# A change to a kernel

A Trainium2 kernel in raw Bass. Each change is traced through the code before it is run; then its result is given, and at the end why.

## The inputs

From the reference program:

~~~python
kernel_name = 'mk_flamingo_gated_d2_seqx_r4_b79a64'
~~~

The reference program's inputs, by name, type and shape:

~~~text
x: float32 [2, 512, 512]
ctx_1024: float32 [2, 1024, 256]
mask_BxS2_bf1: bool [2, 1024]
g_xattn: float32 [2]
g_ffn: float32 [2]
L0_xattn_Wq: float32 [512, 2048]
L0_xattn_Wk: float32 [256, 1024]
L0_xattn_Wv: float32 [256, 1024]
L0_xattn_Wo: float32 [2048, 512]
L0_ffn_ln_w: float32 [512]
L0_ffn_ff_ln_w: float32 [512]
L0_ffn_wq: float32 [512, 2048]
L0_ffn_wk: float32 [512, 512]
L0_ffn_wv: float32 [512, 512]
L0_ffn_wo: float32 [2048, 512]
L0_ffn_wg: float32 [512, 16]
L0_ffn_w1: float32 [16, 512, 512]
L0_ffn_w3: float32 [16, 512, 512]
L0_ffn_w2: float32 [16, 512, 512]
L1_xattn_Wq: float32 [512, 512]
L1_xattn_bq: float32 [512]
L1_xattn_Wk: float32 [256, 512]
L1_xattn_bk: float32 [512]
L1_xattn_Wv: float32 [256, 512]
L1_xattn_bv: float32 [512]
L1_xattn_Wkv_dca: float32 [256, 1024]
L1_xattn_bkv_dca: float32 [1024]
L1_xattn_qn_w: float32 [32]
L1_xattn_qn_b: float32 [32]
L1_xattn_kn_w: float32 [32]
L1_xattn_kn_b: float32 [32]
L1_xattn_kn_dca_w: float32 [32]
L1_xattn_kn_dca_b: float32 [32]
L1_xattn_Wo: float32 [512, 512]
L1_xattn_bo: float32 [512]
L1_ffn_w1: float32 [2048, 512]
L1_ffn_b1: float32 [2048]
L1_ffn_w2: float32 [512, 2048]
L1_ffn_b2: float32 [512]
~~~

## The kernel

This version passes the check below. Parts that the changes do not touch are left out, as marked.

~~~python
from contextlib import ExitStack
import numpy as np
import concourse.bass as bass
from concourse import mybir
P = 128
BANK = 512
F32 = mybir.dt.float32
F32R = mybir.dt.float32r
BF16 = mybir.dt.bfloat16
U8 = mybir.dt.uint8
I32 = mybir.dt.int32
ALU = mybir.AluOpType
ACT = mybir.ActivationFunctionType
AX = mybir.AxisListType
B, S, D = 2, 512, 512
S2, DV = 1024, 256
T = B * S
NT = T // P
QT = S // P
KC = D // P
# ... lines 21 to 26 left out
        self.total = len(plan)
# ... lines 28 to 36 left out
def program(nc, a, out):
    ctx = ExitStack()
    with ctx:
        def sem(name):
            return ctx.enter_context(nc.semaphore(name))
        def keep(name, shape, dt=F32):
            return ctx.enter_context(nc.sbuf_tensor(name, shape, dt))
        pairs = [ctx.enter_context(nc.psum_tensor(f"pair{i}", [P, 2 * BANK], F32)) for i in range(4)]
        banks = [pairs[i // 2][:, (i % 2) * BANK:(i % 2 + 1) * BANK] for i in range(8)]
        x = keep("x", [P, NT * D])
        hslot = keep("hslot", [P, 2 * D])
        ident = keep("ident", [P, P])
# ... lines 49 to 51 left out
        stats = keep("stats", [P, NT * 6])
        mv = keep("mv", [P, NT * 2])
        std = keep("std", [P, NT])
        rstd = keep("rstd", [P, NT])
        eps = keep("eps", [P, 2])
        scrap = keep("scrap", [P, 64])
        nw = keep("nw", [P, 6])
        part = keep("part", [P, 2])
        x3 = x[:, :].rearrange("p (t d) -> p t d", t=NT)
        s_const, s_x, s_gate, s_eps, s_out = sem("s_const"), sem("s_x"), sem("s_gate"), sem("s_eps"), sem("s_out")
        s_tgate, s_idr = sem("s_tgate"), sem("s_idr")
        programs = {"SP": [], "ACT": [], "PE": [], "DVE": [], "POOL": []}
        s_stat, s_mv, s_std, s_rstd = [sem(f"ln_{n}") for n in ("stat", "mv", "std", "rstd")]
        def statistics(n, before, more=0):
# ... lines 66 to 108 left out
            programs["PE"].append(tensor)
# ... lines 110 to 129 left out
        def sb(name, shape, dt=F32):
            return phase.enter_context(nc.sbuf_tensor(name, shape, dt))
# ... lines 132 to 138 left out
        def transpose_context(n, ctxT3, cslot, before=None):
# ... lines 140 to 166 left out
            programs["PE"].append(tensor)
# ... lines 168 to 225 left out
            def turns(engine, body):
                body(0, 0, "first")
                with engine.Fori(0, NKV - 1) as g:
                    body(g, 1, "")
                    body(g + 1, 0, "")
                body(NKV - 1, 1, "last")
                body(NKV, 0, "after")
# ... lines 233 to 236 left out
                def load(g):
                    c1, c2 = (slice(g * HD, (g + 1) * HD), slice(g * GW, (g + 1) * GW)) if isinstance(g, int) else (
                        bass.ds(g * HD, HD), bass.ds(g * GW, GW))
                    for name, cols, dst in (("Wk", c1, wk), ("Wq", c2, wq), ("Wv", c1, wv)):
                        sp.dma_start(dst[:, :, :], a[f"L0_xattn_{name}"].rearrange("(c p) n -> p c n", p=P)[:, :, cols]).then_inc(s_w, 16)
# ... lines 242 to 282 left out
                    def reciprocal(n):
                        if n < 0 and not before:
                            dve.memset(scrap[:, 8 + n % 2:9 + n % 2], 0.0)
                            return
                        dve.wait_ge(s_ex, NS * h + n + 1)
                        col = slice(n % NS, n % NS + 1)
                        dve.reciprocal(rtotal[:, col], total[:, col]).then_inc(s_rt, 1)
# ... lines 290 to 477 left out
            programs["PE"].append(tensor)
# ... lines 479 to 570 left out
            programs["PE"].append(tensor)
# ... lines 572 to 641 left out
            def turns(engine, body):
                body(0, 0, "first")
                with engine.Fori(0, NKV - 1) as g:
                    body(g, 1, "")
                    body(g + 1, 0, "")
                body(NKV - 1, 1, "last")
                body(NKV, 0, "after")
# ... lines 649 to 651 left out
                def load(g):
                    c1, c2 = (slice(g * HD, (g + 1) * HD), slice(g * GW, (g + 1) * GW)) if isinstance(g, int) else (
                        bass.ds(g * HD, HD), bass.ds(g * GW, GW))
                    for name, cols, dst in (("wq", c2, slice(0, GW)), ("wk", c1, slice(GW, GW + HD)), ("wv", c1, slice(GW + HD, PW))):
                        sp.dma_start(wraw[:, :, dst], a[f"L0_ffn_{name}"].rearrange("(c p) n -> p c n", p=P)[:, :, cols]).then_inc(s_w, 16)
# ... lines 657 to 707 left out
                    def reciprocal(n):
                        if n < 0 and not before:
                            dve.memset(scrap[:, 16 + n % 2:17 + n % 2], 0.0)
                            return
                        dve.wait_ge(s_ex, NS * h + n + 1)
                        col = slice(n % RING, n % RING + 1)
                        dve.reciprocal(rtotal[:, col], total[:, col]).then_inc(s_rt, 1)
# ... lines 715 to 988 left out
            programs["PE"].append(tensor)
# ... lines 990 to 993 left out
        NE, TOPK, HID = 16, 4, 512
        HC = HID // P
# ... lines 996 to 1009 left out
        ZHD, ZHPG, ZNG = 32, 4, 4
        ZNH = ZHPG * ZNG
        ZDCA = 16
        ZNK = S2 // P
        zk = nc.dram_tensor("z_k", (2, ZNG, P, B * S2), F32, kind="Internal").ap()
        zq = nc.dram_tensor("z_q", (2, ZNG, P, T), F32, kind="Internal").ap()
        zv = nc.dram_tensor("z_v", (ZNG, B, P, ZNK, ZNG // 2 * 6 * ZHD), F32, kind="Internal").ap()
# ... lines 1017 to 1024 left out
        s_pj, s_add, s_wh, s_wi = attention_sems[12:]
        PJ0, ADD0, WH0, WI0 = attention_counts[12:]
# ... lines 1027 to 1032 left out
            def step(ins):
                state["done"] += 1
                ins.then_inc(s_dx, 1)
                dve.wait_ge(s_dx, state["base"] + state["done"])
# ... lines 1037 to 1045 left out
        def key_values(stage):
            HD, HPG, NG, NH, DCA, NK = ZHD, ZHPG, ZNG, ZNH, ZDCA, ZNK
# ... lines 1048 to 1064 left out
            with ExitStack() as first_use:
                def fu(name, shape, dt=F32):
                    return first_use.enter_context(nc.sbuf_tensor(name, shape, dt))
# ... lines 1068 to 1077 left out
            PJ, FT = banks[2:6], banks[6:8]
# ... lines 1079 to 1360 left out
                kv_steps("PE", pe, "turned")
# ... lines 1362 to 1365 left out
                kv_steps("PE", pe, "picked")
# ... lines 1367 to 1372 left out
                    kv_steps("PE", pe, place)
# ... lines 1374 to 1376 left out
                def step(ins):
                    nonlocal steps
                    steps += 1
                    ins.then_inc(s_ch, 1)
                    dve.wait_ge(s_ch, steps)
# ... lines 1382 to 1434 left out
            programs["PE"].append(tensor)
# ... lines 1436 to 1442 left out
        def experts():
            NH = T // BANK
# ... lines 1445 to 1455 left out
            with ExitStack() as few_only:
                rows = few_only.enter_context(nc.sbuf_tensor("e_rows", [P, CT, D], F32))
# ... lines 1458 to 1478 left out
            def load(sp, n, e, kind):
                if not isinstance(e, int):
                    src = a[f"L0_ffn_{kind}"][bass.ds(e, 1), :, :].rearrange("e (c p) n -> p (e c) n", p=P)
                else:
                    src = a[f"L0_ffn_{kind}"][e].rearrange("(c p) n -> p c n", p=P)
                sp.dma_start(raw[n % 2][:, :, :], src).then_inc(s_in[n % 2], 16)
# ... lines 1485 to 1487 left out
                def body(i, s, last):
                    e = i * 2 + s
                    for k, kind in enumerate(("w2", "w1", "w3")):
                        if last and k:
                            continue
                        sp.wait_ge(s_lo, 3 * e + k + 1)
                        load(sp, 3 * s + k, e + (1 if k else 0), kind)
# ... lines 1495 to 1534 left out
                def body(i, s, last):
                    e = i * 2 + s
                    low(pool, w2, 3 * e + 3, s)
                    if not last:
                        low(pool, w1[1 - s], 3 * e + 4, (3 * s + 1) % 2)
                        low(pool, w3[1 - s], 3 * e + 5, (3 * s + 2) % 2)
# ... lines 1541 to 1609 left out
                def body(i, s, last):
                    e = i * 2 + s
                    for k, kind in enumerate(("w2", "w1", "w3")):
                        if not (last and k):
                            if k < 2:
                                sp.wait_ge(s_lo, 2 * e + k + 1)
                            else:
                                sp.wait_ge(s_lo2, e + 1)
                            load(sp, 3 * s + k, e + (1 if k else 0), kind)
# ... lines 1619 to 1861 left out
            programs["PE"].append(either(every_tensor, few_tensor))
            return s_back, s_freed
        s_back, s_freed = experts()
# ... lines 1865 to 1870 stand in the diff
            MAIN = S2 - DCA
            HALF = S // 2
            LAG, RING = 3, 4
            STACK = 3 * HD
            PAIR = HPG // 2
            NU = HPG * QT
            TURNS = B * NG
            SLOTS = 4
            KVU, KVO, KVL = B + NC_T, 2 * (B + NC_T), NC_T
            STEPS = NT + TLAG + 2
            most = sb("z_most", [P, RING, 2])
            total = sb("z_total", [P, RING, 2])
            rtotal = sb("z_rtotal", [P, RING, 2])
            carry = sb("z_carry", [P, RING])
            with ExitStack() as back:
                def bb(name, shape, dt=F32):
                    return back.enter_context(nc.sbuf_tensor(name, shape, dt))
# ... lines 1888 to 1891 left out
            with ExitStack() as front:
                def fb(name, shape, dt=F32):
                    return front.enter_context(nc.sbuf_tensor(name, shape, dt))
# ... lines 1895 to 1900 left out
                wmean = fb("z_qwmean", [P, (KC + 1) * NH])
                var, dev, rdev = [fb(f"z_q{n}", [P, NT * NH]) for n in ("var", "dev", "rdev")]
                wqraw = fb("z_wqraw", [P, KC, D])
                wq = [fb(f"z_wq{i}", [P, KC, D], F32R) for i in range(2)]
# ... lines 1905 to 1918 left out
            PJ, FT, XT = banks[0:4], banks[4:6], banks[6:8]
# ... lines 1920 to 1942 left out
            def load_keys(sp, j, b):
                for k, x in enumerate((0, 0, 1)):
                    src = zk[x, j, :, b * S2:(b + 1) * S2] if isinstance(j, int) else zk[x, bass.ds(j, 1), :, b * S2:(b + 1) * S2].rearrange("o p t -> (o p) t")
                    sp.dma_start(kS[b][k * HD:(k + 1) * HD, :, :].bitcast(F32), src.rearrange("(h d) t -> d h t", d=HD)).then_inc(s_ld[b], 16)
            def load_queries(sp, j, b):
                for k, x in enumerate((0, 1, 0)):
                    src = zq[x, j, :, b * S:(b + 1) * S] if isinstance(j, int) else zq[x, bass.ds(j, 1), :, b * S:(b + 1) * S].rearrange("o p t -> (o p) t")
                    sp.dma_start(qS[b][k * HD:(k + 1) * HD, :, :].bitcast(F32), src.rearrange("(h d) t -> d h t", d=HD)).then_inc(s_ld[b], 16)
            def load_values(sp, j, b):
                src = zv[j, b] if isinstance(j, int) else zv[bass.ds(j, 1), b, :, :, :].rearrange("o p k d -> (o p) k d")
                sp.dma_start(vS[b][:, :, :, :].rearrange("p k i d -> p k (i d)").bitcast(F32), src).then_inc(s_ld[b], 16)
            def load_out(sp, j):
                for i in range(PAIR):
                    for h in range(2):
                        first = (i * 2 + h) * HD
                        src = a["L1_xattn_Wo"][(slice(first, first + HD) if isinstance(j, int) else bass.ds(j * GW + first, HD)), :]
# ... lines 1959 to 1966 stand in the diff
                        sp.wait_ge(s_ov, OV0 + PAIR * (B * j + b + 1))
# ... lines 1968 to 1973 stand in the diff
                dve.wait_ge(s_wi, WI0 + 48)
                centre(wqraw[:, :, :].rearrange("p c (h d) -> p (c h) d", d=HD), wmean[:, 0:KC * NH], s_cw)
                dve.wait_ge(s_const, CONST0 + KV_CONSTS + 32)
                centre(head_columns(bq[:, :]), wmean[:, KC * NH:], None)
                dve.tensor_scalar(tbo[:, :], tbo[:, :], tgate[:, 1:2], None, ALU.mult).then_inc(s_cw, 1)
            CW0, WH1, XL0 = 1 + VC + 1, 8, B
            def inner_add(dve, k):
                for t in range(k * QT, (k + 1) * QT):
                    if t == k * QT:
                        dve.wait_ge(s_back[k], 16)
                    dve.scalar_tensor_tensor(x3[:, t, :], y3[:, t, :], tgate[:, 2:3], x3[:, t, :], ALU.mult, ALU.add).then_inc(s_x1, 1)
            def inner_half(dve, k):
                tiles = range(k * QT, (k + 1) * QT)
# ... lines 1987 to 1992 left out
            def inner_root(act, k):
                act.wait_ge(s_mv, 2 * NT + (k + 1) * QT)
                act.activation(std[:, k * QT:(k + 1) * QT], mv[:, :].rearrange("p (t k) -> p t k", k=2)[:, k * QT:(k + 1) * QT, 1], ACT.Sqrt,
                               bias=eps[:, 0:1]).then_inc(s_std, 1)
# ... lines 1997 to 2094 left out
            def front_tensor(pe):
                for s in range(STEPS):
# ... lines 2097 to 2106 left out
                    if 0 <= u < NT:
# ... lines 2108 to 2116 left out
                        mm.then_inc(s_pj, 1)
                    u = s - TLAG - 1
                    if 0 <= u < NT:
                        pe.wait_ge(s_nrm, KVU + u + 1)
                        if u >= 2:
                            pe.wait_ge(s_fh, KVU + u - 1)
                        for j in range(NG):
                            mm = pe.transpose(FT[u % 2][:, j * P:(j + 1) * P],
# ... lines 2125 to 2130 stand in the diff
                with engine.Fori(0, NG - 1) as g:
# ... lines 2132 to 2137 stand in the diff
                def body(g, b, part):
                    h, before, own = B * g + b, part != "first", part != "after"
                    def reciprocal(n):
                        dve.wait_ge(s_ex, EX0 + 2 * (NU * h + n + 1))
                        dve.reciprocal(rtotal[:, n % RING, :], total[:, n % RING, :]).then_inc(s_rt, 1)
                    def low(n):
                        q = n % QT
                        for i in range(2):
                            dve.wait_ge(s_th, TH0 + 2 * (NU * h + n) + i + 1)
                            k = slice(i * NK // 2, (i + 1) * NK // 2)
                            cols = slice(q * P, (q + 1) * P)
                            dve.tensor_tensor(pT[1][:, k, cols], TR[i][:, :].rearrange("p (k n) -> p k n", n=P),
# ... lines 2150 to 2155 stand in the diff
                            dve.tensor_reduce(most[:, w, 1:2], SC[n % 2][:, MAIN:], AX.X, ALU.max, negate=True).then_inc(s_sm, 1)
                        if own if n >= 1 else before:
                            reciprocal(n - 1)
                        if own if n >= LAG else before:
                            low(n - LAG)
                        t = n - OUT_AT
                        if before and 0 <= t < QT:
# ... lines 2163 to 2169 stand in the diff
                    def high(n):
                        q = n % QT
                        for i in range(2):
                            act.wait_ge(s_tr, TR0 + 2 * (NU * h + n) + i + 1)
                            act.activation(pT[0][:, i * NK // 2:(i + 1) * NK // 2, q * P:(q + 1) * P],
                                           TR[i][:, :].rearrange("p (k n) -> p k n", n=P), ACT.Copy).then_inc(s_th, 1)
                    def outputs(i, count):
                        act.wait_ge(s_ov, OV0 + count)
                        act.activation(oT[:, i, :], banks[i][:, :], ACT.Copy).then_inc(s_oa, 1)
                    for n in range(NU):
                        w = n % RING
                        if own if n >= LAG else before:
                            high(n - LAG)
                        if own:
                            act.wait_ge(s_sm, SM0 + NU * h + n + 1)
# ... lines 2185 to 2195 stand in the diff
                        return
                    h = B * g + b
                    for n in range(NU):
                        w = n % RING
                        pool.wait_ge(s_rt, RT0 + NU * h + n + 1)
                        pool.tensor_tensor(carry[:, w:w + 1], rtotal[:, w, 0:1], rtotal[:, w, 0:1], ALU.mult)
# ... lines 2202 to 2208 stand in the diff
                    def transposes(n):
                        pe.wait_ge(s_pn, PN0 + 2 * (NU * h + n + 1))
                        for i in range(2):
                            pe.wait_ge(s_tl, TL0 + 2 * (NU * h + n - 1) + i + 1)
                            for k in range(NK // 2):
                                kk = i * NK // 2 + k
                                mm = pe.transpose(TR[i][:, k * P:(k + 1) * P], p[n % RING][:, kk * P:(kk + 1) * P], ident[:, :])
                            mm.then_inc(s_tr, 1)
                    def values(m):
                        turn, bv, gv = (h, b, g) if m >= 0 else (h - 1, 1 - b, g if b else g - 1)
# ... lines 2219 to 2244 left out
                    for n in range(NU):
# ... lines 2246 to 2257 left out
                        if n % 2 and (own if n >= LAG + 2 else before):
                            values((n - LAG - 2) // 2)
                pe.wait_ge(s_fh, KVU + NT)
                turns(pe, body)
            programs["DVE"].append(centre_vector)
            programs["ACT"].append(front_scalar)
            programs["SP"] += [front_sync, back_sync]
            programs["DVE"] += [front_vector, back_vector]
# ... lines 2266 to 2273 stand in the diff
            HID = 2048
            HC = HID // P
            HB = HID // BANK
            LEAST = 1e-5
# ... lines 2278 to 2398 stand in the diff
                    m = (g - GROUPS) * 2
                    dst, src = w2T[:, m:m + 2, :], src.rearrange("p (m d) -> p m d", m=2)
                if g % 2:
# ... lines 2402 to 2422 stand in the diff
                    s = t % 2
                    act.wait_ge(s_rh, t + 1)
                    if t >= 2:
                        act.wait_ge(s_th, t - 1)
                    act.activation(hq[s][:, :], h[s][:, :], ACT.Copy, bias=-MAGIC).then_inc(s_qh, 1)
                def norm_turned(t):
                    s = t % 2
                    act.wait_ge(s_th, t + 1)
                    if t >= 2:
                        act.wait_ge(s_m1, 2 * (t - 1))
                    act.activation(uT[s][:, :], TRU, ACT.Copy).then_inc(s_eh, 1)
                    act.activation(hqT[s][:, :, :], TRH[:, 0:KC * P].rearrange("p (c n) -> p c n", c=KC), ACT.Copy).then_inc(s_eh, 1)
                def gelu(t):
                    s = t % 2
                    for j in range(2):
                        act.wait_ge(s_m1, 2 * t + j + 1)
                        act.activation(z[s][:, j * 2 * BANK:(j + 1) * 2 * BANK], HID2[j][:, :], ACT.Gelu,
                                       scale=unscale[:, t:t + 1]).then_inc(s_g, 1)
                def hidden_round(t):
# ... lines 2442 to 2445 left out
                    act.activation(zq[s][:, :], z[s][:, :], ACT.Copy, bias=-MAGIC).then_inc(s_qz, 1)
                def hidden_turned(t):
                    s = t % 2
                    for j in range(2):
                        act.wait_ge(s_tz, 2 * t + j + 1)
                        if t >= 2:
# ... lines 2452 to 2461 stand in the diff
                    if t + 1 < NT:
                        gelu(t + 1)
                    if t + 2 < NT:
                        norm_turned(t + 2)
                    hidden_turned(t)
# ... lines 2467 to 2490 stand in the diff
                    if t:
                        pe.wait_ge(s_eh, 2 * t)
                    pe.transpose(TRU, u[s][:, :].bitcast(F32), ident[:, :])
                    for c in range(KC):
                        mm = pe.transpose(TRH[:, c * P:(c + 1) * P], hq[s][:, c * P:(c + 1) * P], identb[:, :])
                    mm.then_inc(s_th, 1)
                def hidden(t):
                    s = t % 2
                    pe.wait_ge(s_eh, 2 * (t + 1))
                    for k in range(HB):
                        if t and k % 2 == 0:
                            pe.wait_ge(s_g, 2 * (t - 1) + k // 2 + 1)
                        cols = slice(k * BANK, (k + 1) * BANK)
                        pe.matmul(HID_B[k][:, :], uT[s][:, :], brows[:, cols], start=True, stop=False)
                        for c in range(KC):
                            mm = pe.matmul(HID_B[k][:, :], hqT[s][:, c, :], w1T[:, c, cols], start=False, stop=(c == KC - 1))
                        if k % 2:
                            mm.then_inc(s_m1, 1)
                def hidden_turn(t):
                    s = t % 2
                    pe.wait_ge(s_qz, t + 1)
                    for j in range(2):
                        if t:
                            pe.wait_ge(s_ez, 2 * (t - 1) + j + 1)
                        for k in range(8):
                            m = j * 8 + k
                            mm = pe.transpose(TRZ[j][:, k * P:(k + 1) * P], zq[s][:, m * P:(m + 1) * P], identb[:, :])
                        mm.then_inc(s_tz, 1)
                def output(t):
                    s = t % 2
                    if t:
                        pe.wait_ge(s_x2, t)
                    for m in range(HC):
                        if m % 8 == 0:
# ... lines 2525 to 2536 stand in the diff
                        hidden(t + 2)
# ... lines 2538 to 2545 stand in the diff
            programs["PE"].append(tensor)
        bit_ffn()
        phase.close()
        block = ctx.enter_context(nc.Block())
# ... lines 2550 to 2569 left out
def constants():
# ... lines 2571 to 2577 left out
    part = np.stack([np.arange(P) < P - 16, np.arange(P) >= P - 16], axis=1).astype(np.float32)
# ... lines 2579 to 2604 left out
~~~

## The check

Each version is built for the chip and then run in the instruction-level simulator with its race detector on. The run must end, and the outputs must be finite and agree with the reference within bounds. A version can fail by a data race, a semaphore race, a deadlock, NaN or inf, wrong values, a read of memory that it has not written, or a refusal by the build. The simulator fills memory that was never written with NaN and refuses most reads of bytes that still belong to an earlier tile. The race detector takes semaphore waits and drains, with what follows from them, as order. Queue order serves between TensorE's matmuls and transposes, except in the row-tile case below; on another engine it does not order a compute instruction's write after an earlier compute instruction's read, whatever the distance. It also counts as data races, when nothing orders them, two engines on one PSUM bank and 32-partition quadrant, reads included; two matmuls from different row tiles of one tiling mode into one bank and quadrant; and two Pool instructions in which different Q7 cores both read or both write the same 16 partitions, the cores being counted from each operand's start partition. A wait on an engine's compute instruction covers its earlier compute instructions. Most reads of SBUF or PSUM bytes last written under another tensor's name are refused, padding included.

## Change 1, to the kernel above

~~~diff
--- before.py
+++ after.py
@@ -1865,6 +1865,7 @@
         s_x1 = sem("s_x1")
         phase.close()
         phase = ExitStack()
+        ffn = {}
         def cross_attention_1():
             HD, HPG, NG, NH, DCA, NK = ZHD, ZHPG, ZNG, ZNH, ZDCA, ZNK
             GW = HPG * HD
@@ -1959,8 +1960,10 @@
                         for n in range(2):
                             sp.dma_start(wo[(2 * h + n) * HD:(2 * h + n + 1) * HD, i, :], src).then_inc(s_wo, 16)
             def back_sync(sp):
-                with sp.Fori(0, NG - 1) as j:
+                sp.wait_ge(s_pj, PJ0 + KVO + NT)
+                for j in range(NG - 1):
                     for b in range(B):
+                        ffn["loads"](sp, B * j + b)
                         sp.wait_ge(s_sc, SC0 + NU * (B * j + b + 1))
                         load_queries(sp, j + 1, b)
                         load_keys(sp, j + 1, b)
@@ -1968,6 +1971,8 @@
                         load_values(sp, j + 1, b)
                     sp.wait_ge(s_wd, WD0 + QT * (B * j + B))
                     load_out(sp, j + 1)
+                for h in range(B * (NG - 1), TURNS):
+                    ffn["loads"](sp, h)
             def centre_vector(dve):
                 state, step, centre = centring(dve)
                 state["base"] = kv["centring"]["done"]
@@ -2125,6 +2130,7 @@
                                               kt[u % 4][:, j * HPG:(j + 1) * HPG, :].rearrange("p h d -> p (h d)"), ident[:, :])
                         mm.then_inc(s_ft, 1)
             OUT_AT = LAG + 2
+            MEAN_AT = 42
             assert LAG % 2 and OUT_AT + QT <= LAG + 2 + NU // 2
             def turns(engine, body):
                 body(0, 0, "first")
@@ -2132,6 +2138,10 @@
                     body(g, 1, "")
                     body(g + 1, 0, "")
                 body(NG - 1, 1, "last")
+                body(NG, 0, "after")
+            def every_turn(engine, body):
+                for h in range(TURNS):
+                    body(h // B, h % B, "first" if h == 0 else "last" if h == TURNS - 1 else "")
                 body(NG, 0, "after")
             def back_vector(dve):
                 dve.wait_ge(s_tb, NT)
@@ -2150,6 +2160,12 @@
                                               pT[0][:, k, cols].bitcast(F32), ALU.subtract).then_inc(s_tl, 1)
                     for n in range(NU):
                         w = n % RING
+                        if own and h * NU + n == MEAN_AT:
+                            ffn["means"](dve)
+                        if part == "last" and n == NU - 4:
+                            ffn["statistics"](dve, 0)
+                        if part == "after" and n == 4:
+                            ffn["first norms"](dve)
                         if own:
                             dve.wait_ge(s_sc, SC0 + NU * h + n + 1)
                             dve.tensor_reduce(most[:, w, 0:1], SC[n % 2][:, 0:MAIN], AX.X, ALU.max, negate=True)
@@ -2163,7 +2179,7 @@
                             dve.wait_ge(s_w, QT * (h - 1) + t + 1)
                             xt = x3[:, (1 - b) * QT + t, :]
                             dve.scalar_tensor_tensor(xt, banks[1][:, :], tgate[:, 1:2], xt, ALU.mult, ALU.add).then_inc(s_wd, 1)
-                turns(dve, body)
+                every_turn(dve, body)
             def back_scalar(act):
                 def body(g, b, part):
                     h, before, own = B * g + b, part != "first", part != "after"
@@ -2185,11 +2201,15 @@
                             for k, cols in enumerate((slice(0, MAIN), slice(MAIN, S2))):
                                 act.activation(p[w][:, cols], SC[n % 2][:, cols], ACT.Exp,
                                                bias=most[:, w, k:k + 1], accum_out=total[:, w, k:k + 1]).then_inc(s_ex, 1)
+                        if own:
+                            ffn["magnitudes"](act, h * NU + n)
+                        if part == "after" and n == LAG:
+                            ffn["root"](act, 0)
                         if before and n == OUT_AT - 1:
                             outputs(1, PAIR * h)
                         if own and n == OUT_AT - 1 + NU // 2:
                             outputs(0, PAIR * h + 1)
-                turns(act, body)
+                every_turn(act, body)
             def back_gpsimd(pool):
                 def body(g, b, part):
                     if part == "after":
@@ -2202,7 +2222,8 @@
                         for k, cols in enumerate((slice(0, MAIN), slice(MAIN, S2))):
                             pool.tensor_scalar(p[w][:, cols], p[w][:, cols], rtotal[:, w, k:k + 1], 1.0,
                                                ALU.mult, ALU.mult).then_inc(s_pn, 1)
-                turns(pool, body)
+                        ffn["weights"](pool, h * NU + n)
+                every_turn(pool, body)
             def back_tensor(pe):
                 def body(g, b, part):
                     h, before, own = B * g + b, part != "first", part != "after"
@@ -2266,8 +2287,8 @@
             programs["ACT"] += [front_scalar_tiles, back_scalar]
             programs["POOL"] += [front_gpsimd, back_gpsimd]
             programs["PE"] += [front_tensor, back_tensor]
-            return (s_wd, WD0 + QT * TURNS), (s_pj, PJ0 + KVO + NT)
-        x2_done, x1_read = cross_attention_1()
+            return (s_wd, WD0 + QT * TURNS), (s_wd, WD0 + QT * (TURNS - 1))
+        x2_done, half_done = cross_attention_1()
         phase.close()
         phase = ExitStack()
         def bit_ffn():
@@ -2278,121 +2299,207 @@
             MAGIC = 1.5 * 2.0 ** 23
             TOP = 127.0
             GROUPS = 8
-            raw2, w1T = sb("f_raw2", [P, KC, HID]), sb("f_w1T", [P, KC, HID], BF16)
-            identb, ones = sb("f_identb", [P, P], BF16), sb("f_ones", [P, P])
-            raw = [sb("f_raw1", [P, HC, D]), raw2]
-            wq = [sb("f_wq1", [P, HC, D], BF16), sb("f_wq2", [P, KC, HID], BF16)]
-            w2T = sb("f_w2T", [P, HC, D], BF16)
-            size, wmean, winv = sb("f_size", [P, 2]), sb("f_wmean", [P, 2]), sb("f_winv", [P, 2])
-            brows, b2 = sb("f_brows", [4, HID], F32R), sb("f_b2", [P, D])
+            CH, AHEAD = 4, 3
+            w1T, w2T = sb("f_w1T", [P, KC, HID], BF16), sb("f_w2T", [P, HC, D], BF16)
+            z = [sb(f"f_z{s}", [P, HID]) for s in range(2)]
+            sb("f_gap", [P, 64])
+            with ExitStack() as late:
+                braw = late.enter_context(nc.sbuf_tensor("f_braw", [2, HID], F32))
+                blow = late.enter_context(nc.sbuf_tensor("f_blow", [2, HID], F32R))
+            ring = [sb(f"f_ring{i}", [P, HID]) for i in range(2)]
+            wq1, wq2 = sb("f_wq1", [P, HC, D], BF16), sb("f_wq2", [P, KC - 1, HID], BF16)
+            identb = sb("f_identb", [P, P], BF16)
+            b2 = sb("f_b2", [P, D])
             h = [sb(f"f_h{s}", [P, D]) for s in range(2)]
             hq = [sb(f"f_hq{s}", [P, D], BF16) for s in range(2)]
             hqT = [sb(f"f_hqT{s}", [P, KC, P], BF16) for s in range(2)]
             u = [sb(f"f_u{s}", [P, 4], F32R) for s in range(2)]
             uT = [sb(f"f_uT{s}", [4, P], F32R) for s in range(2)]
-            with ExitStack() as early:
-                braw = early.enter_context(nc.sbuf_tensor("f_braw", [2, HID], F32))
-                blow = early.enter_context(nc.sbuf_tensor("f_blow", [2, HID], F32R))
-            z = [sb(f"f_z{s}", [P, HID]) for s in range(2)]
             zq = [sb(f"f_zq{s}", [P, HID], BF16) for s in range(2)]
             zqT = [sb(f"f_zqT{s}", [P, HC, P], BF16) for s in range(2)]
             o = [sb(f"f_o{s}", [P, D]) for s in range(2)]
             most, scale = sb("f_most", [P, 2 * NT]), sb("f_scale", [P, 2 * NT])
             unscale = sb("f_unscale", [P, 2 * NT])
+            sb("f_gap2", [P, (216864 - 165472) // 4])
+            wq2_last = sb("f_wq2_last", [P, HID], BF16)
+            brows = sb("f_brows", [4, HID], F32R)
+            size, total, wmean, winv = sb("f_size", [P, 2, CH]), sb("f_total", [P, 2]), sb("f_wmean", [P, 2]), sb("f_winv", [P, 2])
+            sizes = nc.dram_tensor("f_sizes", (2, P, CH), F32, kind="Internal").ap()
             HID_B, HID2, OUT_B = banks[0:HB], pairs[0:2], banks[4]
             TRH, TRU = banks[5][:, :].bitcast(BF16), banks[5][0:4, 2 * P:3 * P]
             TRZ = [banks[6 + i][:, :].bitcast(BF16) for i in range(2)]
-            WTB = [pairs[2 + i // 2][:, (i % 2) * BANK:(i % 2 + 1) * BANK].bitcast(BF16) for i in range(4)]
+            WTB = [banks[k][:, :].bitcast(BF16) for k in (6, 7, 4, 5)]
             s_w = [sem("f_w1"), sem("f_w2")]
-            s_b, s_size, s_sum, s_mean, s_wr, s_wq, s_wt, s_wa, s_wd = [
-                sem(f"f_{n}") for n in ("b", "size", "sum", "mean", "wr", "wq", "wt", "wa", "wd")]
+            s_b, s_red, s_sum, s_mean, s_wr, s_wq, s_wt, s_wa, s_wd = [
+                sem(f"f_{n}") for n in ("b", "red", "sum", "mean", "wr", "wq", "wt", "wa", "wd")]
             s_ch, s_rh, s_rz, s_qh, s_qz, s_th, s_tz, s_eh, s_ez, s_m1, s_g, s_m2, s_x2 = [
                 sem(f"f_{n}") for n in ("ch", "rh", "rz", "qh", "qz", "th", "tz", "eh", "ez", "m1", "g", "m2", "x2")]
-            CH, AHEAD = 4, 3
-            def chunk(t3, k):
-                n = t3.shape[1] // CH
-                return t3[:, k * n:(k + 1) * n, :]
+            CHUNKS = 2 * CH
+            SIZED, ROUNDED = 0, 48
+            def source(i):
+                if i < CH:
+                    return a["L1_ffn_w1"].rearrange("(t p) d -> p t d", p=P)[:, i * HC // CH:(i + 1) * HC // CH, :]
+                return a["L1_ffn_w2"].rearrange("(t p) d -> p t d", p=P)[:, i - CH:i - CH + 1, :]
+            def load(sp, i):
+                n = (HC // CH) if i < CH else 1
+                sp.dma_start(ring[i % 2][:, :].rearrange("p (t d) -> p t d", t=n), source(i)).then_inc(s_w[i % 2], 16)
+            def loads(sp, turn):
+                if turn == 0:
+                    load(sp, 0)
+                    load(sp, 1)
+                    for i in range(2, 5):
+                        sp.wait_ge(s_red, i - 1)
+                        load(sp, i)
+                elif turn == 1:
+                    for i in range(5, CHUNKS):
+                        sp.wait_ge(s_red, i - 1)
+                        load(sp, i)
+                elif turn == 2:
+                    sp.wait_ge(s_red, CHUNKS)
+                    for w in range(2):
+                        sp.dma_start(sizes[w], size[:, w, :]).then_inc(s_sum, 16)
+                    load(sp, 1)
+                    sp.wait_ge(s_sum, 32)
+                    sp.dma_start(ring[0][:, 0:2 * P * CH], sizes.rearrange("w p k -> (w p k)").partition_broadcast(P)).then_inc(s_sum, 16)
+                    sp.wait_ge(s_mean, 2)
+                    load(sp, 0)
+                elif turn < 7:
+                    for i in {3: (2, 3), 4: (4,), 5: (5, 6), 6: (7,)}[turn]:
+                        sp.wait_ge(s_wq, i - 1)
+                        load(sp, i)
+                else:
+                    sp.wait_ge(s_wq, CHUNKS - 1)
+                    sp.dma_start(braw[:, :], a["L1_ffn_b1"].partition_broadcast(2)).then_inc(s_b, 16)
+                    sp.wait_ge(s_wr, 2 * CHUNKS + 2)
+                    sp.dma_start(brows[2:4, :].bitcast(F32), blow[:, :].bitcast(F32)).then_inc(s_b, 16)
+            def means(dve):
+                dve.wait_ge(s_sum, 48)
+                for w in range(2):
+                    dve.tensor_reduce(total[:, w:w + 1], ring[0][:, w * P * CH:(w + 1) * P * CH], AX.X, ALU.add).then_inc(s_mean, 1)
+                dve.wait_ge(s_mean, 2)
+                dve.tensor_scalar(wmean[:, :], total[:, :], 1.0 / (HID * D), LEAST, ALU.mult, ALU.max).then_inc(s_mean, 1)
+                dve.wait_ge(s_mean, 3)
+                dve.reciprocal(winv[:, :], wmean[:, :]).then_inc(s_mean, 1)
+            def magnitudes(act, slot):
+                if slot < SIZED + 4 * CHUNKS and slot % 4 == 3:
+                    i = (slot - SIZED) // 4
+                    act.wait_ge(s_w[i % 2], 16 * (i // 2 + 1))
+                    act.activation(ring[i % 2][:, :], ring[i % 2][:, :], ACT.Abs,
+                                   accum_out=size[:, i // CH, i % CH:i % CH + 1]).then_inc(s_red, 1)
+            def weights(pool, slot):
+                if ROUNDED <= slot < ROUNDED + 8 * CHUNKS:
+                    i, part = (slot - ROUNDED) // 8, slot % 8
+                    w, r = i // CH, ring[i % 2][:, :]
+                    if part == 1:
+                        pool.wait_ge(s_w[i % 2], 16 * (CH + i // 2 + 1))
+                        pool.wait_ge(s_mean, 4)
+                        pool.tensor_scalar(r, r, winv[:, w:w + 1], 1.0, ALU.mult, ALU.min).then_inc(s_wr, 1)
+                    elif part == 3:
+                        pool.wait_ge(s_wr, 2 * i + 1)
+                        pool.tensor_scalar(r, r, -1.0, MAGIC, ALU.max, ALU.add).then_inc(s_wr, 1)
+                    elif part == 5:
+                        pool.wait_ge(s_wr, 2 * i + 2)
+                        k = i % CH
+                        dst = wq1[:, k * HC // CH:(k + 1) * HC // CH, :].rearrange("p t d -> p (t d)") if w == 0 else (
+                            wq2[:, k, :] if k < CH - 1 else wq2_last[:, :])
+                        pool.tensor_scalar(dst, r, -MAGIC, 1.0, ALU.add, ALU.mult).then_inc(s_wq, 1)
+                elif slot == ROUNDED + 8 * CHUNKS + 1:
+                    pool.wait_ge(s_b, 16)
+                    pool.tensor_copy(brows[0:2, :], braw[:, :]).then_inc(s_wr, 1)
+                elif slot == ROUNDED + 8 * CHUNKS + 3:
+                    pool.wait_ge(s_wr, 2 * CHUNKS + 1)
+                    pool.tensor_tensor(blow[:, :], braw[:, :], brows[0:2, :].bitcast(F32), ALU.subtract).then_inc(s_wr, 1)
+                elif slot == ROUNDED + 8 * CHUNKS + 5:
+                    pool.tensor_copy(identb[:, :], ident[:, :]).then_inc(s_wr, 1)
+            def half_statistics(dve, k):
+                tiles = range(k * QT, (k + 1) * QT)
+                dve.wait_ge(*(half_done, x2_done)[k])
+                for t in tiles:
+                    dve.bn_stats(stats[:, 6 * t:6 * t + 6], x3[:, t, :]).then_inc(s_stat, 1)
+                for t in tiles:
+                    dve.wait_ge(s_stat, 3 * NT + t + 1)
+                    dve.bn_aggr(mv[:, 2 * t:2 * t + 2], stats[:, 6 * t:6 * t + 6]).then_inc(s_mv, 1)
+            def half_root(act, k):
+                act.wait_ge(s_mv, 3 * NT + (k + 1) * QT)
+                act.activation(std[:, k * QT:(k + 1) * QT], mv[:, :].rearrange("p (t k) -> p t k", k=2)[:, k * QT:(k + 1) * QT, 1], ACT.Sqrt,
+                               bias=eps[:, 0:1]).then_inc(s_std, 1)
+            def half_inverse(dve, k):
+                dve.wait_ge(s_std, 4 + k + 1)
+                dve.reciprocal(rstd[:, k * QT:(k + 1) * QT], std[:, k * QT:(k + 1) * QT]).then_inc(s_rstd, 1)
+                dve.wait_ge(s_rstd, 4 + k + 1)
+            ffn["loads"], ffn["means"], ffn["weights"] = loads, means, weights
+            ffn["magnitudes"] = magnitudes
+            ffn["statistics"], ffn["root"] = half_statistics, half_root
             def sync(sp):
-                sp.wait_ge(*x1_read)
-                sp.dma_start(raw[0][:, :, :], a["L1_ffn_w1"].rearrange("(t p) d -> p t d", p=P)).then_inc(s_w[0], 16)
                 sp.wait_ge(*x2_done)
-                sp.dma_start(raw[1][:, :, :], a["L1_ffn_w2"].rearrange("(t p) d -> p t d", p=P)).then_inc(s_w[1], 16)
-                sp.dma_start(braw[:, :], a["L1_ffn_b1"].partition_broadcast(2)).then_inc(s_b, 16)
                 sp.dma_start(b2[:, :], a["L1_ffn_b2"].partition_broadcast(P)).then_inc(s_b, 16)
-                sp.wait_ge(s_mean, 4)
-                sp.dma_start(brows[2:4, :].bitcast(F32), blow[:, :].bitcast(F32)).then_inc(s_b, 16)
                 out3 = out.rearrange("b (t p) d -> p (b t) d", p=P)
                 with sp.Fori(0, NT // 2) as i:
                     sp.wait_ge(s_x2, 2 * (i + 1))
                     sp.dma_start(out3[:, bass.ds(i * 2, 2), :], x3[:, bass.ds(i * 2, 2), :]).then_inc(s_out, 16)
                 sp.wait_ge(s_out, 16 * (NT // 2))
+            steps = 0
+            def step(dve, ins):
+                nonlocal steps
+                steps += 1
+                ins.then_inc(s_ch, 1)
+                dve.wait_ge(s_ch, steps)
+            def scales(dve, src, n, w):
+                m, q = most[:, n:n + 1], scale[:, n:n + 1]
+                step(dve, dve.tensor_reduce(m, src, AX.X, ALU.max, apply_absolute_value=True))
+                step(dve, dve.tensor_scalar(m, m, LEAST, None, ALU.max))
+                step(dve, dve.reciprocal(q, m))
+                step(dve, dve.tensor_scalar(q, q, TOP, None, ALU.mult))
+                step(dve, dve.tensor_scalar(unscale[:, n:n + 1], m, 1.0 / TOP, wmean[:, w:w + 1], ALU.mult, ALU.mult))
+                return q
+            def norm(dve, t):
+                s = t % 2
+                if t >= 2:
+                    dve.wait_ge(s_qh, t - 1)
+                    dve.wait_ge(s_th, t - 1)
+                step(dve, dve.tensor_scalar(h[s][:, :], x3[:, t, :], mv[:, 2 * t:2 * t + 1], rstd[:, t:t + 1], ALU.subtract, ALU.mult))
+                q = scales(dve, h[s][:, :], t, 0)
+                twice = q.to_broadcast([P, 2])
+                step(dve, dve.tensor_scalar(u[s][:, 0:4:2], twice, winv[:, 0:1], None, ALU.mult))
+                step(dve, dve.scalar_tensor_tensor(u[s][:, 1:4:2], twice, winv[:, 0:1], u[s][:, 0:4:2].bitcast(F32), ALU.mult, ALU.subtract))
+                dve.tensor_scalar(h[s][:, :], h[s][:, :], q, MAGIC, ALU.mult, ALU.add).then_inc(s_rh, 1)
+            def first_norms(dve):
+                half_inverse(dve, 0)
+                for t in range(2):
+                    norm(dve, t)
+            ffn["first norms"] = first_norms
             def vector(dve):
-                dve.wait_ge(*x2_done)
-                dve.memset(ones[:, :], 1.0).then_inc(s_mean, 1)
-                dve.wait_ge(s_sum, 1)
-                dve.tensor_scalar(wmean[:, :], HID_B[0][:, 0:2], 1.0 / (HID * D), LEAST, ALU.mult, ALU.max).then_inc(s_mean, 1)
-                dve.wait_ge(s_mean, 2)
-                dve.reciprocal(winv[:, :], wmean[:, :]).then_inc(s_mean, 1)
-                dve.wait_ge(s_mean, 3)
-                for w in range(2):
-                    for k in range(CH):
-                        c = chunk(raw[w], k)
-                        dve.tensor_scalar(c, c, winv[:, w:w + 1], 1.0, ALU.mult, ALU.min).then_inc(s_wr, 1)
-                        dve.wait_ge(s_wr, 2 * (w * CH + k) + 1)
-                        dve.tensor_scalar(c, c, -1.0, MAGIC, ALU.max, ALU.add).then_inc(s_wr, 1)
-                dve.wait_ge(s_size, 4)
-                dve.tensor_tensor(blow[:, :], braw[:, :], brows[0:2, :].bitcast(F32), ALU.subtract).then_inc(s_mean, 1)
-                for g in range(1, 2 * GROUPS, 2):
+                for g in range(1, GROUPS, 2):
                     dve.wait_ge(s_wt, g + 1)
                     turned(dve, g)
-                dve.wait_ge(s_rstd, 5)
-                steps = 0
-                def step(ins):
-                    nonlocal steps
-                    steps += 1
-                    ins.then_inc(s_ch, 1)
-                    dve.wait_ge(s_ch, steps)
-                def scales(src, n, w):
-                    m, q = most[:, n:n + 1], scale[:, n:n + 1]
-                    step(dve.tensor_reduce(m, src, AX.X, ALU.max, apply_absolute_value=True))
-                    step(dve.tensor_scalar(m, m, LEAST, None, ALU.max))
-                    step(dve.reciprocal(q, m))
-                    step(dve.tensor_scalar(q, q, TOP, None, ALU.mult))
-                    step(dve.tensor_scalar(unscale[:, n:n + 1], m, 1.0 / TOP, wmean[:, w:w + 1], ALU.mult, ALU.mult))
-                    return q
-                def norm(t):
-                    s = t % 2
-                    if t >= 2:
-                        dve.wait_ge(s_qh, t - 1)
-                        dve.wait_ge(s_th, t - 1)
-                    step(dve.tensor_scalar(h[s][:, :], x3[:, t, :], mv[:, 2 * t:2 * t + 1], rstd[:, t:t + 1], ALU.subtract, ALU.mult))
-                    q = scales(h[s][:, :], t, 0)
-                    twice = q.to_broadcast([P, 2])
-                    step(dve.tensor_scalar(u[s][:, 0:4:2], twice, winv[:, 0:1], None, ALU.mult))
-                    step(dve.scalar_tensor_tensor(u[s][:, 1:4:2], twice, winv[:, 0:1], u[s][:, 0:4:2].bitcast(F32), ALU.mult, ALU.subtract))
-                    dve.tensor_scalar(h[s][:, :], h[s][:, :], q, MAGIC, ALU.mult, ALU.add).then_inc(s_rh, 1)
                 def hidden_scale(t):
                     s = t % 2
                     dve.wait_ge(s_g, 2 * (t + 1))
-                    q = scales(z[s][:, :], NT + t, 1)
+                    q = scales(dve, z[s][:, :], NT + t, 1)
                     dve.tensor_scalar(z[s][:, :], z[s][:, :], q, MAGIC, ALU.mult, ALU.add).then_inc(s_rz, 1)
                 def add_out(t):
                     s, n = t % 2, NT + t
                     dve.wait_ge(s_m2, t + 1)
-                    step(dve.scalar_tensor_tensor(o[s][:, :], OUT_B[:, :], unscale[:, n:n + 1], b2[:, :], ALU.mult, ALU.add))
+                    step(dve, dve.scalar_tensor_tensor(o[s][:, :], OUT_B[:, :], unscale[:, n:n + 1], b2[:, :], ALU.mult, ALU.add))
                     dve.scalar_tensor_tensor(x3[:, t, :], o[s][:, :], tgate[:, 3:4], x3[:, t, :], ALU.mult, ALU.add).then_inc(s_x2, 1)
+                half_statistics(dve, 1)
+                norm(dve, 2)
+                for g in range(GROUPS + 1, 2 * GROUPS, 2):
+                    dve.wait_ge(s_wt, g + 1)
+                    turned(dve, g)
+                half_inverse(dve, 1)
                 dve.wait_ge(s_b, 48)
-                for t in range(AHEAD):
-                    norm(t)
                 for t in range(NT):
                     hidden_scale(t)
                     if t + AHEAD < NT:
-                        norm(t + AHEAD)
+                        norm(dve, t + AHEAD)
                     if t:
                         add_out(t - 1)
                 add_out(NT - 1)
+            def bank_of(g):
+                return WTB[g % (4 if g < GROUPS else 2)]
             def turned(engine, g):
-                src = WTB[g % 4][:, :]
+                src = bank_of(g)
                 if g < GROUPS:
                     dst = w1T[:, g // 2, (g % 2) * 8 * P:(g % 2 + 1) * 8 * P]
                 else:
@@ -2402,21 +2509,8 @@
                     engine.tensor_copy(dst, src).then_inc(s_wd, 1)
                 else:
                     engine.activation(dst, src, ACT.Copy).then_inc(s_wa, 1)
-            def sizes(act):
-                act.wait_ge(*x2_done)
-                for w in range(2):
-                    act.wait_ge(s_w[w], 16)
-                    act.activation(wq[w][:, :, :], raw[w][:, :, :], ACT.Abs, accum_out=size[:, w:w + 1]).then_inc(s_size, 1)
             def scalar(act):
-                act.activation(identb[:, :], ident[:, :], ACT.Copy).then_inc(s_size, 1)
-                for w in range(2):
-                    for k in range(CH):
-                        act.wait_ge(s_wr, 2 * (w * CH + k) + 2)
-                        act.activation(chunk(wq[w], k), chunk(raw[w], k), ACT.Copy, bias=-MAGIC).then_inc(s_wq, 1)
-                    if w == 0:
-                        act.wait_ge(s_b, 32)
-                        act.activation(brows[0:2, :], braw[:, :], ACT.Copy).then_inc(s_size, 1)
-                for g in range(0, 2 * GROUPS, 2):
+                for g in range(0, GROUPS, 2):
                     act.wait_ge(s_wt, g + 1)
                     turned(act, g)
                 def norm_round(t):
@@ -2452,10 +2546,15 @@
                             act.wait_ge(s_m2, t - 1)
                         act.activation(zqT[s][:, j * 8:(j + 1) * 8, :], TRZ[j].rearrange("p (m n) -> p m n", m=8), ACT.Copy).then_inc(s_ez, 1)
                 norm_round(0)
+                norm_round(1)
+                half_root(act, 1)
                 norm_turned(0)
-                norm_round(1)
-                norm_turned(1)
-                gelu(0)
+                for g in range(GROUPS, 2 * GROUPS, 2):
+                    act.wait_ge(s_wt, g + 1)
+                    turned(act, g)
+                    if g == GROUPS + 2:
+                        norm_turned(1)
+                        gelu(0)
                 norm_round(2)
                 for t in range(NT):
                     hidden_round(t)
@@ -2467,24 +2566,25 @@
                     if t + AHEAD < NT:
                         norm_round(t + AHEAD)
             def tensor(pe):
-                pe.wait_ge(s_mean, 1)
-                pe.wait_ge(s_size, 2)
-                pe.matmul(HID_B[0][:, 0:2], ones[:, :], size[:, :], start=True, stop=True).then_inc(s_sum, 1)
-                pe.wait_ge(s_size, 3)
-                for g in range(2 * GROUPS):
-                    pe.wait_ge(s_wq, CH if g < GROUPS else 2 * CH)
+                def weight_turn(g):
                     if g >= 4:
-                        pe.wait_ge((s_wa, s_wd)[g % 2], (g - 4) // 2 + 1)
+                        last = g - 4 if g < GROUPS + 4 else g - 2
+                        pe.wait_ge((s_wa, s_wd)[g % 2], last // 2 + 1)
                     for k in range(8):
                         if g < GROUPS:
-                            src = wq[0][:, (g % 2) * 8 + k, (g // 2) * P:(g // 2 + 1) * P]
+                            src = wq1[:, (g % 2) * 8 + k, (g // 2) * P:(g // 2 + 1) * P]
                         else:
-                            m = (g - GROUPS) * 2 + k // 4
-                            src = wq[1][:, k % 4, m * P:(m + 1) * P]
-                        mm = pe.transpose(WTB[g % 4][:, k * P:(k + 1) * P], src, identb[:, :])
+                            m, c = (g - GROUPS) * 2 + k // 4, k % 4
+                            src = (wq2[:, c, :] if c < KC - 1 else wq2_last[:, :])[:, m * P:(m + 1) * P]
+                        mm = pe.transpose(bank_of(g)[:, k * P:(k + 1) * P], src, identb[:, :])
                     mm.then_inc(s_wt, 1)
-                pe.wait_ge(s_wa, GROUPS)
-                pe.wait_ge(s_wd, GROUPS)
+                pe.wait_ge(s_wr, 2 * CHUNKS + 3)
+                pe.wait_ge(s_wq, CHUNKS)
+                pe.wait_ge(*x2_done)
+                for g in range(GROUPS):
+                    weight_turn(g)
+                pe.wait_ge(s_wa, GROUPS // 2)
+                pe.wait_ge(s_wd, GROUPS // 2)
                 def norm_turn(t):
                     s = t % 2
                     pe.wait_ge(s_qh, t + 1)
@@ -2525,12 +2625,19 @@
                             pe.wait_ge(s_ez, 2 * t + m // 8 + 1)
                         mm = pe.matmul(OUT_B[:, :], zqT[s][:, m, :], w2T[:, m, :], start=(m == 0), stop=(m == HC - 1))
                     mm.then_inc(s_m2, 1)
-                pe.wait_ge(s_b, 48)
+                pe.wait_ge(s_b, 32)
                 norm_turn(0)
-                hidden(0)
+                for g in range(GROUPS, GROUPS + 4):
+                    weight_turn(g)
+                    if g == GROUPS + 1:
+                        hidden(0)
                 norm_turn(1)
+                for g in range(GROUPS + 4, 2 * GROUPS):
+                    weight_turn(g)
                 hidden(1)
                 norm_turn(2)
+                pe.wait_ge(s_wa, GROUPS)
+                pe.wait_ge(s_wd, GROUPS)
                 for t in range(NT):
                     hidden_turn(t)
                     if t + 2 < NT:
@@ -2538,8 +2645,6 @@
                     output(t)
                     if t + AHEAD < NT:
                         norm_turn(t + AHEAD)
-            programs["ACT"].append(sizes)
-            statistics(3, x2_done, 1)
             programs["SP"].append(sync)
             programs["DVE"].append(vector)
             programs["ACT"].append(scalar)
~~~

### Trace

1. The diff, hunk by hunk.
- A dict `ffn` is created before `cross_attention_1`.
- `back_sync` becomes a static loop, first waits `s_pj`, and calls `ffn["loads"]` each turn.
- `MEAN_AT = 42` and `every_turn` are added. DVE, ACT and Pool are unrolled; PE keeps `turns`.
- `back_vector`, `back_scalar` and `back_gpsimd` gain hooks for means, statistics, first norms, magnitudes, root and weights.
- The return pair becomes `half_done` = `s_wd` at `WD0 + QT * (TURNS - 1)`.
- The `bit_ffn` layout changes: two 8 KiB rings, `braw`/`blow` aliased to them, gaps, a DRAM `f_sizes`, `WTB` on banks 6, 7, 4, 5, and new semaphore uses.
- `vector`, `scalar` and `tensor` interleave the second weight's transposes with the first tiles. `bank_of(g)` and `weight_turn(g)` are new. The PE wait on `s_b` drops from 48 to 32.
- The old `sizes` and `statistics(3, ...)` are removed.

2. Slots. NU = 4 * 4 = 16 and TURNS = 8, so slots run 0..127. `magnitudes` acts at slots 3, 7, ..., 31 on chunks 0..7. `loads` at turn 0 loads 0 and 1, then 2..4 behind `s_red` 1..3; turn 1 loads 5..7 behind `s_red` 4..6. Chunk i reuses the ring of chunk i-2, whose Abs raised `s_red` to i-1. The reuse is closed.

3. Does SP at turn 2 deadlock? It waits `s_red` 8 (slot 31), sends both halves of `size`, waits `s_sum` 32, broadcasts 1024 floats into ring 0, then waits `s_mean` 2. DVE reaches `means` at slot 42, inside turn 2, whose operands were loaded by SP before this point. `means` waits `s_sum` 48. There is no cycle.

4. Pool weights. Chunk i occupies slots 48+8i..55+8i, and `s_wq` reaches i+1 at slot 53+8i. Turn 3 waits `s_wq` 1 and 2 (slots 53, 61). Turn 5 waits 4 and 5 (77, 85), turn 6 waits 6 (93), turn 7 waits 7 (101). Each producer lies in the same turn as its wait or in an earlier one. `s_w[i % 2]` needs 16 * (4 + i//2 + 1): four loads per ring for magnitudes, then the second pass. Counts agree.

5. Ring aliases. `braw` lies over ring 0 and `blow` over ring 1, each 8192 bytes. The `braw` DMA follows `s_wq` 7, the last read of ring 0 (chunk 6). Pool writes `blow` at slot 115 behind `s_wr` 17, which covers its earlier chunk 7 read. `brows[2:4]` is sent behind `s_wr` 18. These close.

6. Statistics. `half_done` is 28 increments above WD0. Batch 0's last residual (turn 6) lands during turn 7 at n = 5..8, and DVE asks at n = 12. `half_root` counts follow `3 * NT + 4`, and `s_std` 5 meets `half_inverse`, with ACT's root at "after" n = 3 and DVE at n = 4. No deadlock here.

7. Space. The top block is 216864 + 4096 + 8192 = 229152 bytes, plus the small tensors: 32 for `f_size` and three of 8, at most 128 when padded to 32 each. That gives 229280, below 229376. The attention tensors that the lower buffers lie over are left out, so their disjointness cannot be settled here.

8. `s_b` on PE. Three DMAs raise it: `braw`, `brows[2:4]`, `b2`. `braw` is complete before `brows[2:4]` is issued. `b2` is issued after `x2_done`, which depends on neither DMA landing. Can `pe.wait_ge(s_b, 32)` be met by `braw` plus `b2`? The Trainium skill's "DMA: Bandwidth & Descriptors" says completion is not FIFO per issuing engine. No printed wait before this one orders the `brows[2:4]` DMA's end, so `hidden(0)` can read rows 2 and 3 unordered. This is a fault, though in practice the small copy is issued well before `b2`.

9. PSUM bank reuse in `weight_turn`. For g < 8, `bank_of` cycles over 4 banks, and waiting for g-4 is right: g = 4 waits `s_wa` 1, g = 7 waits `s_wd` 2. For g >= 8, it is `WTB[g % 2]`, banks 6 and 7 only.
- g = 8 writes bank 6, last used by g = 4; it waits `s_wa` 3. Right, and PE has already waited for both at 4.
- g = 9 writes bank 7, last used by g = 5; it waits `s_wd` 3. Right.
- g = 10 writes bank 6, last used by g = 8. The line is `last = g - 4 if g < GROUPS + 4 else g - 2`, so last = 6 and the wait is `s_wa` 4. ACT's `turned(8)` is the fifth increment, so it is not covered.
- g = 11 writes bank 7, last used by g = 9. last = 7, the wait is `s_wd` 4, and DVE's `turned(9)` is the fifth.
- g = 12 has last = 10 and waits `s_wa` 6, which is right again.

10. Does anything between them supply the order? After g = 9 PE runs `hidden(0)`, which waits `s_eh` 2. ACT raises that in `norm_turned(0)`, before `turned(8)`. With t = 0 there is no `s_g` wait. `norm_turn(1)` comes after g = 11. So nothing makes PE wait for `turned(8)` or `turned(9)`.

11. Consequence. ACT's copy of bank 6 after `s_wt` 9 and PE's g = 10 transposes into the same bank and quadrants are unordered. DVE's case is looser still: before waiting for `s_wt` 10 it runs `half_statistics(dve, 1)` and the whole of `norm(dve, 2)`. PE can overwrite bank 7 first and spoil part of `w2T`. The PSUM page says that two engines on one bank and quadrant at once raise a collision.

12. Other placements. `norm_turn(0)` uses bank 5 after `s_wa`/`s_wd` 4, which drains banks 4 and 5. `hidden(0)` uses banks 0..3, apart from 6 and 7. `hidden_turn(0)` uses banks 6 and 7 after `s_wa`/`s_wd` 8. These close.

13. Ranking. The missing waits at g = 10 and g = 11 hold on every schedule, because no printed wait supplies the order. The `s_b` wait is also open and comes slightly earlier on PE; it leaves an unordered read of `brows` and could be reported as a semaphore race. The expected first report is a data race, with the semaphore race the main alternative.

Verdict before the run: it fails with a data race (chance of passing: 4 in 100).

### Result

The version failed with a semaphore race.

~~~text
SemaphoreRace: PE (I-10966) waits for semaphore $234 f_b >= 32, which can be met by SP (I-605) (incremented it to 32) and also by SP (I-607) (incremented it to 48): on hardware the wait may pass after either.
~~~

## Trying a fix

Step 8 found it: PE's `pe.wait_ge(s_b, 32)` on $234 also passes on `braw` plus `b2` (SP I-607). SP must wait for 32 before issuing `b2`, which needs no new semaphore. Step 9's short waits at g = 10 and 11 are mended too.

~~~diff
--- before.py
+++ after.py
@@ -2433,4 +2433,5 @@
             def sync(sp):
                 sp.wait_ge(*x2_done)
+                sp.wait_ge(s_b, 32)
                 sp.dma_start(b2[:, :], a["L1_ffn_b2"].partition_broadcast(P)).then_inc(s_b, 16)
                 out3 = out.rearrange("b (t p) d -> p (b t) d", p=P)
@@ -2569,5 +2570,5 @@
                 def weight_turn(g):
                     if g >= 4:
-                        last = g - 4 if g < GROUPS + 4 else g - 2
+                        last = g - 4 if g < GROUPS + 2 else g - 2
                         pe.wait_ge((s_wa, s_wd)[g % 2], last // 2 + 1)
                     for k in range(8):
~~~

Increments from `b2` now follow the 32 that PE counts, and DVE still waits for 48. At g = 10 and 11 PE waits for `s_wa` 5 and `s_wd` 5; `turned(8)` and `turned(9)` need only `s_wt` 9 and 10 and the first tile's turn, so no cycle arises. The main risk is a data race or stale bytes in the early writes to `f_h` and the rings, whose overlap with attention tensors rests on left-out lines. Chance of passing: 70 in 100.

The patched version gave wrong values.

~~~text
output 0 (2, 512, 512): relative error 4.524e-01 (under 2e-2 is asked for); farthest at (1, 99, 242): 0.07881852239370346 for 0.7713238000869751
~~~

### A second try, on top of the first

The semaphore race is gone, and no race is reported now; wrong values that it hid show instead. The error of 4.524e-01 in output 0 fits a wrong weight slice. In `load_out` the row slice for an int `j` is `slice(first, first + HD)`, without `j * GW`; only the `bass.ds` form adds it. Before the change, `back_sync` passed a `Fori` register, so groups 1 to 3 took the `bass.ds` form. The line `for j in range(NG - 1):` set the fault off: `load_out(sp, j + 1)` now passes the ints 1, 2 and 3, and each reads rows 0 to 127 of `L1_xattn_Wo` again, where rows 128, 256 and 384 onward are due. A repair can add `j * GW` in the int branch. The int forms in `load_keys`, `load_queries` and `load_values` already index `j`.

~~~diff
--- before.py
+++ after.py
@@ -1957,5 +1957,5 @@
                     for h in range(2):
                         first = (i * 2 + h) * HD
-                        src = a["L1_xattn_Wo"][(slice(first, first + HD) if isinstance(j, int) else bass.ds(j * GW + first, HD)), :]
+                        src = a["L1_xattn_Wo"][(slice(j * GW + first, j * GW + first + HD) if isinstance(j, int) else bass.ds(j * GW + first, HD)), :]
                         for n in range(2):
                             sp.dma_start(wo[(2 * h + n) * HD:(2 * h + n + 1) * HD, i, :], src).then_inc(s_wo, 16)
~~~

Groups 1 to 3 again multiply by their own 128 rows of `L1_xattn_Wo`, while a call with `j` = 0 is unchanged; shapes, waits and DMA counts stay the same. The quantised weight layout, the sums over 1024 sizes and the bias rows agree when recounted. The remaining risk is a second value fault in left-out lines, such as another int branch, masked by this one. Chance of passing: 92 in 100.

The patched version passed the check.

The pass confirms that the three edits suffice together, though no run tested the `GROUPS + 2` hunk alone; the patched version was not run on a chip. It cures the faults, giving up the overlap of the `brows[2:4]` and `b2` copies. "SP must wait" is false: PE waiting for 48 serves too. "need only" is false: `turned(8)` also follows `half_root(act, 1)`, and `turned(9)` follows `norm(dve, 2)`.

## Why change 1 failed

Before the change PE waited for `s_b` 48, the sum of all three DMAs, so the order in which they landed did not matter. For a lower count, an increment that the wait does not count is safe when it is ordered after the wait, or after the increments that the wait counted. The increment of `b2` was ordered after neither. The DVE wait for 48 was sound already.

The bank reuse has its own rule. TensorE's queue order does not order it against a copy by ACT or DVE, so g = 10 and g = 11 need the fifth increment of `s_wa` and `s_wd`. The wrong values came from an integer branch that was right only for 0, the one integer passed to it before the change.

A chip could be harmed by the first fault too. The Trainium skill's "DMA: Bandwidth & Descriptors" says that with two DMAs in flight on one semaphore, the later one's early engine completions can fill the count. `hidden(0)` could then read stale rows 2 and 3 of `brows` (not run).

The trace in hindsight. Step 8 found the reported fault, but step 13 put it second. Step 13 itself notes that the `s_b` wait "comes slightly earlier on PE": `pe.wait_ge(s_b, 32)` stands before `weight_turn(8)`, while the bank reuse starts at g = 10. The reason that step 13 gives for ranking the later fault first, that no printed wait supplies the order, holds for both faults. The remark in step 8 that the small copy is issued well before `b2` orders nothing.

Step 8 is also wrong that `x2_done` depends on neither DMA landing. It depends on `braw` through Pool's wait for `s_b` 16 at slot 113; only `brows[2:4]` is left open.

Steps 9 to 11 recount correctly: g = 10 and g = 11 waited for 4 where 5 is needed. The patched version mends this with `GROUPS + 2`, but no run reported that fault.

No step visited `load_out(sp, j + 1)`. Step 1 records the static loop without following the integer `j` into the branches that test for it. The first try overlooked this as well, and its run gave wrong values; the patched version adds `j * GW` and passes.

To carry over. When a DMA wait is lowered below the semaphore's final count, list every DMA that raises it and check that the increment of each one that the wait does not count is ordered after the increments that it counts, or after the wait itself. When a `Fori` becomes a Python loop, read each `isinstance(j, int)` branch for values other than 0.
